# A change to a kernel

A Trainium2 kernel in raw Bass. Each change is traced through the code before it is run; then its result is given, and at the end why.

## The inputs

The reference program's inputs, by name, type and shape:

~~~text
L0_attn_hidden_states: float32 [8, 512, 512]
L0_attn_w_q: float32 [512, 512]
L0_attn_w_kv: float32 [64, 512]
L0_attn_w_proj: float32 [512, 512]
L0_attn_b_proj: float32 [512]
L0_ffn_gate_w: float32 [32, 512]
L0_ffn_gate_bias: float32 [32]
L0_ffn_fc1_w: float32 [256, 512]
L0_ffn_fc2_w: float32 [512, 256]
L0_ffn_w1: float32 [32, 256, 256]
L0_ffn_w2: float32 [32, 256, 256]
L0_ffn_shared_up_w: float32 [1024, 512]
L0_ffn_shared_down_w: float32 [512, 1024]
~~~

## The kernel

This version passes the check below. Parts that the changes do not touch are left out, as marked.

~~~python
import numpy as np
import concourse.bass as bass
from concourse import mybir
from contextlib import ExitStack
F32 = mybir.dt.float32
F32R = mybir.dt.float32r
U32 = mybir.dt.uint32
I32 = mybir.dt.int32
ALU = mybir.AluOpType
ACT = mybir.ActivationFunctionType
AX = mybir.AxisListType
P = 128
B, S, D = 8, 512, 512
T = B * S
TB = S // P
G = T // P
KC = D // P
NH, HD = 16, 32
LAT, INTER, E = 256, 256, 32
NG, GE = 4, 8
# ... lines 21 to 25 left out
FG = LAT + E
# ... lines 27 to 33 left out
WIDTHS = dict(ident=P, tri=P, mask=S, cosq=S, sinq=S, cosk=S, sink=S, token=G, earlier=NG * NG, tile=9, lane=1, spare=1)
# ... lines 35 to 43 left out
def at(i, per, n):
    return i * per + (BASE + n)
def three(pe, out, lhs, rhs, first, last):
    (lh, ll), (rh, rl) = lhs, rhs
    pe.matmul(out, ll, rh, start=first, stop=False)
    pe.matmul(out, lh, rl, start=False, stop=False)
    return pe.matmul(out, lh, rh, start=False, stop=last)
# ... lines 51 to 68 left out
def front(nc, x, consts, fc1g, xnt_hi, xnt_lo, xh, xlo, rows, cst, logits, spare, weights):
    with ExitStack() as ctx:
        def sb(name, shape, dt=F32):
            return ctx.enter_context(nc.sbuf_tensor(name, shape, dt))
        def sem(name):
            return ctx.enter_context(nc.semaphore(name))
        R = 2
        ident = cst[:, COL["ident"]]
        wst = spare[:, 0:KC * FG].rearrange("p (c n) -> p c n", c=KC)
        whi = sb("f_whi", [P, KC, FG], F32R)
        wlo = sb("f_wlo", [P, KC, FG], F32R)
        xt = [sb(f"f_xt{u}", [P, TB, D]) for u in range(R)]
        hi, lo = [sb("f_hi", [P, KC, S], F32R), xh], [sb("f_lo", [P, KC, S], F32R), xlo]
# ... lines 82 to 89 left out
        pt = [ctx.enter_context(nc.psum_tensor(f"f_pt{c}", [P, S], F32)) for c in range(KC)]
        pf = [ctx.enter_context(nc.psum_tensor(f"f_pf{i}", [P, S], F32)) for i in range(TB)]
# ... lines 92 to 114 left out
        def first(i):
# ... lines 116 to 119 left out
        def _(sp):
            for s_ in xnt_saved:
                sp.sem_inc(s_, 16 * BASE)
            def load(i, u):
                if not first(i):
# ... lines 125 to 132 left out
            def store_halves(i, u):
# ... lines 134 to 136 left out
                for half_of, to in ((hi, xnt_hi), (lo, xnt_lo)):
                    sp.dma_start(to[bass.ds(group(i, u), 1)].rearrange("a p c s -> (a p) c s"),
# ... lines 139 to 144 left out
        def _(act):
# ... lines 146 to 150 left out
            act.dma_start(ident, consts[:, COL["ident"]]).then_inc(ident_in, 16)
            act.dma_start(cst[:, P:NCONST], consts[:, P:NCONST]).then_inc(cst_in, 16)
            act.wait_ge(w_in, 16)
            nc.scalar.activation(whi[:, :, :], wst[:, :, :], ACT.Copy).then_inc(whi_made, 1)
# ... lines 155 to 157 left out
            def high(i, u):
                act.wait_ge(xnt_done, after(i, u, TB, TB))
                if not first(i):
                    act.wait_ge(xnt_saved[u % R], stored(i, u - R))
                act.wait_ge(fc_done, after(i, u - R, TB, TB))
                for c in range(KC):
                    nc.scalar.activation(hi[u % R][:, c, :], pt[c][:, :], ACT.Copy).then_inc(hi_made, 1)
            def latent(i, u):
                if not first(i):
                    act.wait_ge(xl_saved[u % R], xl_stored(i, u - R))
                act.wait_ge(lg_made, after(i, u - R, TB, TB))
                for t in range(TB):
                    act.wait_ge(fc_done, after(i, u, TB, t + 1))
                    nc.scalar.activation(xl[u % R][:, t, :], pf[t][:, 0:FG], ACT.Copy).then_inc(xl_made, 1)
# ... lines 172 to 174 left out
            def high_pieces(i, u):
                for k in range(*PIECES_OF[i * R + u]):
                    act.wait_ge(piece_in[k % UNDER_WAY], 16 * (k // UNDER_WAY + 1))
                    nc.scalar.activation(part(2, PIECES[k]), part(1, PIECES[k]), ACT.Copy).then_inc(piece_hi_made, 1)
# ... lines 179 to 186 left out
        def _(pe):
# ... lines 188 to 190 left out
            def turn(i, u):
                pe.wait_ge(lo_made, after(i, u, KC, 0))
                for t in range(TB):
                    pe.wait_ge(xn_made, after(i, u, TB, t + 1))
                    for c in range(KC):
                        mm = pe.transpose(pt[c][:, t * P:(t + 1) * P], xn[:, t, c * P:(c + 1) * P], ident)
                    mm.then_inc(xnt_done, 1)
            def multiply(i, u):
                if first(i) and u == 0:
                    pe.wait_ge(wlo_made, 1)
                pe.wait_ge(lo_made, after(i, u, KC, KC))
                for t in range(TB):
                    pe.wait_ge(xl_made, after(i, u - 1, TB, t + 1))
                    for c in range(KC):
                        tok = slice(t * P, (t + 1) * P)
                        mm = three(pe, pf[t][:, 0:FG], (hi[u % R][:, c, tok], lo[u % R][:, c, tok]),
                                   (whi[:, c, :], wlo[:, c, :]), c == 0, c == KC - 1)
                    mm.then_inc(fc_done, 1)
            in_a_row(((1, turn), (2, multiply)), B, R)
        @block.vector
        def _(dve):
# ... lines 212 to 241 left out
            def low(i, u):
                dve.wait_ge(fc_done, after(i, u - R, TB, TB))
                if not first(i):
                    dve.wait_ge(xnt_saved[u % R], stored(i, u - R))
                for c in range(KC):
                    dve.wait_ge(hi_made, after(i, u, KC, c + 1))
                    nc.vector.tensor_tensor(lo[u % R][:, c, :], pt[c][:, :], hi[u % R][:, c, :].bitcast(F32),
# ... lines 249 to 255 left out
            nc.vector.tensor_tensor(wlo[:, :, :], wst[:, :, :], whi[:, :, :].bitcast(F32), ALU.subtract).then_inc(wlo_made, 1)
# ... lines 257 to 266 left out
COUNT_SLOT, RANK_SLOTS = 8, (10, 11)
class Routing:
    def __init__(self, nc, sb, sem, bias, logits, rows, slots_sb, pads_sb, empty, xs, experts_dram, shifts_dram, cst,
# ... lines 270 to 273 left out
        self.bank = one_bank
# ... lines 275 to 311 left out
    def save_tables(self, sp):
        sp.wait_ge(self.expert_made, 1)
        for at_, of in ((EXPERT_AT, self.expert_i), (DUE_AT, self.due_i)):
            sp.dma_start(self.experts_dram[at_:at_ + 3 * P].rearrange("(p q) -> p q", p=P), of).then_inc(self.expert_saved, 16)
# ... lines 316 to 325 left out
    def exponentials(self, act):
# ... lines 327 to 329 left out
        nc.scalar.activation(self.ones_r[:, :], self.ones, ACT.Copy).then_inc(self.rounded, 1)
        nc.scalar.activation(self.tri_r[:, :], self.cst[:, COL["tri"]], ACT.Copy).then_inc(self.rounded, 1)
    def blocks(self, a):
        return a.rearrange("p (b r) e -> p b r e", r=SHIFT_BLOCK)
    def count_tokens(self, pe):
# ... lines 335 to 337 left out
        out = self.bank[:, 0:NBLOCK * E].rearrange("p (b e) -> p b e", e=E)
# ... lines 339 to 341 left out
    def rank(self, pe, h):
# ... lines 343 to 345 left out
        out = self.bank.rearrange("p (b r e) -> p b r e", r=SHIFT_BLOCK, e=E)
# ... lines 347 to 362 left out
    def add_groups(self, dve):
# ... lines 364 to 367 left out
        first, second = biased.rearrange("p g (n e) -> p (g n) e", e=GE), None
        large, small = self.large, self.small
        while n:
            to = [a[:, 0:G * NG * n].rearrange("p (m e) -> p m e", e=n) for a in (large, small)]
            lower, upper = first[:, :, 0:n], first[:, :, n:2 * n]
            if second is None:
                nc.vector.tensor_tensor(to[0], lower, upper, ALU.max)
                link(nc.vector.tensor_tensor(to[1], lower, upper, ALU.min))
            else:
                between = other[:, :, :].rearrange(flat)[:, 0:G * NG * n].rearrange("p (m e) -> p m e", e=n)
                nc.vector.tensor_tensor(to[0], lower, upper, ALU.max)
                nc.vector.tensor_tensor(between, lower, upper, ALU.min)
                link(nc.vector.tensor_tensor(to[1], second[:, :, 0:n], second[:, :, n:2 * n], ALU.max))
                link(nc.vector.tensor_tensor(to[1], between, to[1], ALU.max))
            first, second = to
# ... lines 383 to 386 left out
        link(nc.vector.tensor_tensor(self.first_g, first.rearrange("p m e -> p (m e)"), second.rearrange("p m e -> p (m e)"), ALU.add))
# ... lines 388 to 392 left out
        earlier = (self.cst[:, COL["earlier"]].rearrange("p (a b) -> p a b", a=NG).unsqueeze(1)
                   .broadcast_to([P, G, NG, NG]))
# ... lines 395 to 404 left out
    def find_largest(self, dve):
        for g in range(G):
            last = self.nc.vector.max(self.top8[:, g, :], self.biased[:, g, :])
        self.link(dve, last)
    def mark_largest(self, dve, h):
        for g in range(h * G // 2, (h + 1) * G // 2):
            last = self.nc.vector.match_replace(out=self.other[:, g, :], in_to_replace=self.top8[:, g, :],
                                                in_values=self.biased[:, g, :], imm_value=BIG)
        self.link(dve, last)
# ... lines 414 to 437 left out
    def lay_out(self, dve):
        nc, link = self.nc, lambda ins: self.link(dve, ins)
        for z in self.tiles:
            last = nc.vector.memset(z[:, 0:16], 0.0)
        dve.wait_ge(self.counted, 1)
        link(nc.vector.tensor_copy(self.count, self.bank[:, (NBLOCK - 1) * E:NBLOCK * E]))
# ... lines 444 to 453 left out
    def place(self, dve, h):
# ... lines 455 to 459 left out
        link(nc.vector.tensor_tensor(self.value, self.bank.rearrange("p (g e) -> p g e", e=E),
# ... lines 461 to 463 left out
        for g in range(G // 2):
            last = nc.vector.max(self.top8[:, h * G // 2 + g, :], self.value[:, g, :])
        link(last)
# ... lines 467 to 483 left out
                                     cst[:, COL["tile"]].unsqueeze(2).broadcast_to([P, 9, E]), ALU.is_le))
        link(nc.vector.tensor_reduce(expert_f, self.owner, AX.X, ALU.add))
        link(nc.vector.tensor_scalar(expert_f, expert_f, float(E - 1), None, ALU.min))
        link(nc.vector.tensor_copy(self.expert_i, expert_f[:, 0:3]))
        for n in range(2):
            link(nc.vector.tensor_tensor(due_f[:, 3 * n:3 * n + 3], expert_f[:, 0:3], expert_f[:, 3 * n + 3:3 * n + 6], ALU.subtract))
            link(nc.vector.tensor_scalar(due_f[:, 3 * n:3 * n + 3], due_f[:, 3 * n:3 * n + 3], 2.0, float(E << n), ALU.is_ge, ALU.mult))
        link(nc.vector.tensor_tensor(due_f[:, 0:3], due_f[:, 0:3], due_f[:, 3:6], ALU.add))
        link(nc.vector.tensor_tensor(self.due_i, due_f[:, 0:3], expert_f[:, 0:3], ALU.add))
        link(nc.vector.tensor_scalar(self.shift_i, self.expert_i, 1, HALF_SUMS.bit_length() - 1,
                                     ALU.bitwise_and, ALU.logical_shift_left))
        link(nc.vector.tensor_copy(self.shift_f, self.shift_i))
        nc.vector.tensor_copy(self.end_i, self.end).then_inc(self.expert_made, 1)
NSLOT = NH + 2
PACE = (B - 1) * NH * TB // (G // 2)
HC = NH // KC
SHALF = S // 2
ROWS = [3, 2, 1, 0]
QR = HC + 1
SPC = [0, 128, 384, 768]
NSP = 10 * P
PROJ_AT = 13
PTC = {0: (0, 0), 1: (512, 128), 3: (896, 384), 2: (1024, 256)}
def q_slot(n):
    return (n - 1) * HC
Q_AT = {q_slot(n): n for n in range(1, KC)}
U_ORDER = []
for _s in range(NH):
    U_ORDER.append(f"up{_s}")
# ... lines 513 to 518 stand in the diff
U_AT = {n: k for k, n in enumerate(U_ORDER)}
def middle(nc, sems, x, bproj, xnt_hi, xnt_lo, xh, xlo, rows, wq, wkv, wproj, wup, wdown, cst, slots_sb, pads_sb, empty, xs, sums, partial,
           logits, biased, picked, ot_flat, bias, experts_dram, shifts_dram, wproj_dram):
    with ExitStack() as ctx:
        def sb(name, shape, dt=F32):
            return ctx.enter_context(nc.sbuf_tensor(name, shape, dt))
        def sem(name):
            return sems.enter_context(nc.semaphore(name))
        def pb(name):
            return ctx.enter_context(nc.psum_tensor(name, [P, S], F32))
        ident = cst[:, COL["ident"]]
        mask = cst[:, COL["mask"]]
        tables = {"q": (cst[:, COL["cosq"]], cst[:, COL["sinq"]]), "k": (cst[:, COL["cosk"]], cst[:, COL["sink"]])}
        (wkv_hi, wkv_lo), (down_hi, down_lo) = [[w.rearrange("p (c n) -> p c n", c=c) for w in pair]
                                                for pair, c in ((wkv, KC), (wdown, SC))]
        (wq_hi, wq_lo), (up_hi, up_lo) = [[w.rearrange("p (n c m) -> p n c m", c=KC, m=P) for w in pair] for pair in (wq, wup)]
        proj_raw, proj_hi, proj_lo = wproj
        kv = sb("m_kv", [P, S])
        with ExitStack() as over:
            q = over.enter_context(nc.sbuf_tensor("m_q", [P, S], F32))
        qlo = sb("m_qlo", [P, S], F32R)
        rot = sb("m_rot", [P, S])
        qhi = sb("m_qhi", [P, S], F32R)
        qs = sb("m_qs", [96, QR, S], F32R)
        ks = sb("m_ks", [96, S], F32R)
        vals = sb("m_vals", [P, TB, HD])
        sc = sb("m_sc", [P, 2, NSP])
        low = sb("m_low", [P, 2, TB])
        total = sb("m_total", [P, 2, TB])
        inv = sb("m_inv", [P, 2, TB])
        ot = ot_flat[:, :].rearrange("p (c s) -> p c s", c=KC)
        with ExitStack() as over:
            pt = over.enter_context(nc.sbuf_tensor("m_pt", [P, HC, NSP], F32))
        sb("m_first", [P, HC * NSP - 2 * KC * S])
        oh, ol = (sb(f"m_o{n}", [P, KC, S], F32R) for n in ("h", "l"))
        relu = sb("m_relu", [P, SHALF])
        sq = sb("m_sq", [P, SHALF])
        sq_parts = sb("m_sq_parts", [P, 2, 2, SHALF], F32R)
        sqhi, sqlo = sq_parts[:, 0, :, :], sq_parts[:, 1, :, :]
        res = sb("m_res", [P, TB, D])
        bp = sb("m_bp", [P, D])
        row = [sb(f"m_row{u}", [P, ROW]) for u in range(2)]
        psS = [pb(f"m_psS{i}") for i in range(2)]
# ... lines 562 to 567 stand in the diff
        qk_copied, hi_made = sem("m_qk_copied"), sem("m_hi_made")
        exp_done, relu_made, sqhi_made = sem("m_exp_done"), sem("m_relu_made"), sem("m_sqhi_made")
        ta_out, tb_out, o_out = sem("m_ta_out"), sem("m_tb_out"), sem("m_o_out")
        rot_step, rotated, lo_made, v_made = sem("m_rot_step"), sem("m_rotated"), sem("m_lo_made"), sem("m_v_made")
        s_out, inv_made, scaled = sem("m_s_out"), sem("m_inv_made"), sem("m_scaled")
        sq_made, sqlo_made, res_made, y_out = sem("m_sq_made"), sem("m_sqlo_made"), sem("m_res_made"), sem("m_y_out")
        xh_in, xlo_in, bp_in, res_in = sem("m_xh_in"), sem("m_xlo_in"), sem("m_bp_in"), sem("m_res_in")
        qs_in = [[sem(f"m_qs_in{u}_{j}") for j in range(HC)] for u in range(2)]
        saved = sem("m_saved")
        row_in = [sem(f"m_row_in{u}") for u in range(2)]
        sent = [sem(f"m_sent{u}") for u in range(2)]
        zeroed = sem("m_zeroed")
        pads_sent = sem("m_pads_sent")
        proj_in, proj_hi_made, proj_lo_made = sem("m_proj_in"), sem("m_proj_hi_made"), sem("m_proj_lo_made")
        oh_made, ol_made = sem("m_oh_made"), sem("m_ol_made")
        routing = Routing(nc, sb, sem, bias, logits, rows, slots_sb, pads_sb, empty, xs, experts_dram, shifts_dram, cst,
                          ot_flat[:, :], biased, picked[:, 0, :, :], picked[:, 1, :, :], [r[:, :] for r in row], psO[:, :])
        all_sent, tables_saved = sem("m_all_sent"), sem("m_tables_saved")
        NQ = 3 * 16
        def stacked(b, c):
            return b * (2 * NQ) + (16 * BASE + NQ * (c // 2 + c % 2))
        def queries_before(b, name):
            c = int(name[1:])
            return before(b if c else b + 1, c)
        def before(b, c):
            return (b, c - 1) if c else (b - 1, KC - 1)
        def sp_program(sp):
            def load_tokens(b, h):
                tok = slice(h * SHALF, (h + 1) * SHALF)
                for to, src, landed in ((xh, xnt_hi, xh_in), (xlo, xnt_lo, xlo_in)):
                    sp.dma_start(to[:, :, tok].bitcast(F32),
                                 src[bass.ds(b, 1)].rearrange("a p c s -> (a p) c s")[:, :, tok]).then_inc(landed, 16)
            def stack(b, c, turn):
                sp.wait_ge(hi_made, at(turn, NQK, QK_AT[f"q{c}"] + 1))
                sp.sem_inc(sp_passed, 1)
                def move(j, k, src):
                    sp.dma_start(qs[k * HD:(k + 1) * HD, (b * NH + c * HC + j) % QR, :].bitcast(F32),
                                 src[j * HD:(j + 1) * HD, :].bitcast(F32)).then_inc(qs_in[c % 2][j], 16)
                for j in range(HC):
                    if b * NH + c * HC + j >= QR:
                        sp.wait_ge(s_done, at(b, NH * TB, TB * (c * HC + j + 1 - QR)))
                    move(j, 0, qhi)
                    move(j, 1, qhi)
                    if j == 0:
                        sp.wait_ge(lo_made, at(turn, NQK, QK_AT[f"q{c}"] + 1))
                    move(j, 2, qlo)
            for j in range(HC):
# ... lines 615 to 619 left out
            def turn(b, last):
# ... lines 621 to 628 left out
                if not last:
                    sp.wait_ge(u_done, at(b, NU, U_AT["q3"] + 1))
# ... lines 631 to 634 left out
                if not last:
                    sp.wait_ge(u_done, at(b, NU, U_AT["up15"] + 1))
# ... lines 637 to 672 left out
                                       empty[:, 0:LAT].unsqueeze(1).broadcast_to([P, 2, LAT])).then_inc(zeroed, 16)
                pool.wait_ge(row_in[g % 2], 16 * (g // 2 + 1))
                pool.sem_inc(pool_passed, 1)
                for k in range(TOPK):
                    scatter(g, k)
                    if k == TOPK // 2 - 1 and g + 1 < G:
                        if g >= 1:
                            pool.wait_ge(sent[(g + 1) % 2], 16 * TOPK * ((g + 1) // 2))
                        load(g + 1)
                fill(g)
            for u in range(2):
                pool.wait_ge(sent[u], 16 * TOPK * G // 2)
            pool.wait_ge(pads_sent, 16 * G)
            pool.wait_ge(zeroed, 16 * len(sums) * (1 + G // 2))
            pool.sem_inc(all_sent, 1)
        def act_program(act, load_first_rows):
            for s_ in (exp_done, relu_made, sqhi_made, ta_out, tb_out, o_out):
                act.sem_inc(s_, BASE)
            act.sem_inc(qk_copied, BASE - 2)
            act.sem_inc(hi_made, BASE - 2)
            act.sem_inc(saved, 16 * BASE)
            def copy_out(b, name):
                act.wait_ge(u_done, at(b, NU, U_AT[name] + 1))
                if name == "kv":
                    act.wait_ge(v_made, at(b, 1, 0))
                    act.wait_ge(lo_made, at(b, NQK, QK_AT["kv"] + 1 - NQK))
                else:
                    bb, cc = queries_before(b, name)
# ... lines 701 to 707 stand in the diff
                    act.wait_ge(s_done, at(b, NH * TB, NH * TB))
                    nc.scalar.activation(ks[:, :], kv[0:96, :], ACT.Copy).then_inc(hi_made, 1)
                else:
                    c = int(name[1:])
                    bb, cc = before(b if c else b + 1, c)
                    for j in range(HC):
                        act.wait_ge(qs_in[cc % 2][j], stacked(bb, cc))
                    nc.scalar.activation(qhi[:, :], q[:, :], ACT.Copy).then_inc(hi_made, 1)
            routing.exponentials(act)
            for name in ("q0", "kv"):
                copy_out(-1, name)
            for name in ("q0", "kv"):
                high(-1, name)
            def batch(b, first):
                def exps(h, i):
                    k = h * TB + ROWS.index(i)
                    act.wait_ge(s_out, at(b, NH * TB, k + 1))
                    if i == ROWS[0]:
                        act.wait_ge(inv_made, at(b, NH, h - 1))
                    cols = sc[:, h % 2, SPC[i]:SPC[i] + (i + 1) * P]
                    nc.scalar.activation(cols, cols, ACT.Exp, bias=low[:, h % 2, i:i + 1], scale=-1.0,
                                         accum_out=total[:, h % 2, i:i + 1]).then_inc(exp_done, 1)
                def tb(h):
                    act.wait_ge(t_done, at(b, 3 * NH, 3 * h + 2))
                    nc.scalar.activation(pt[:, h % HC, 512:1024], psT[1][:, :], ACT.Copy).then_inc(tb_out, 1)
                def ta(h, c):
                    act.wait_ge(t_done, at(b, 3 * NH, 3 * h + (1 if c == 0 else 3)))
                    if c == 0:
# ... lines 736 to 742 stand in the diff
                    if first and c == 1:
                        act.wait_ge(routing.tagged_saved, 16)
                    if c == KC - 1:
                        for k in range(c):
                            nc.scalar.activation(oh[:, k, :], ot[:, k, :], ACT.Copy).then_inc(oh_made, 1)
                        act.sem_inc(o_out, 1)
                        nc.scalar.activation(oh[:, c, :], psO[:, :], ACT.Copy).then_inc(oh_made, 1)
                        return
                    nc.scalar.activation(ot[:, c, :], psO[:, :], ACT.Copy).then_inc(o_out, 1)
                def shared(s):
                    act.wait_ge(u_done, at(b, NU, U_AT[f"up{s}"] + 1))
                    act.wait_ge(sq_made, at(b, NH, s))
                    act.wait_ge(sqhi_made, at(b, NH, s))
                    nc.scalar.activation(relu[:, :], psU[:, 0:SHALF], ACT.Relu).then_inc(relu_made, 1)
                    act.wait_ge(relu_made, at(b, NH, s + 1))
                    act.wait_ge(y_step, at(b, NH, s - 1))
                    nc.scalar.activation(sqhi[:, s % 2, :], relu[:, :], ACT.Square).then_inc(sqhi_made, 1)
                for s in range(NSLOT):
                    t = s - 1
                    if s < NH:
                        for i in ROWS:
                            exps(s, i)
                    if s == 2 and not first:
                        store(b - 1, 1, at(b, 8, 0))
                    if 0 <= t < NH:
                        ta(t, 0)
                    if s < NH:
                        shared(s)
                    if s > HC and s % HC == 1:
                        keep(s // HC - 1)
                    if first and PROJ_AT <= s < PROJ_AT + KC:
                        act.wait_ge(proj_in, 16)
                        c = s - PROJ_AT
                        nc.scalar.activation(proj_hi[:, c, :], proj_raw[:, c, :], ACT.Copy).then_inc(proj_hi_made, 1)
                    if s - 2 in Q_AT:
# ... lines 778 to 786 stand in the diff
                    high(b, "q0")
                    high(b, "kv")
                else:
                    act.wait_ge(all_sent, 1)
                    load_first_rows(act)
                store(b, 0, at(b, 8, 6))
            def store(b, half, added):
                act.wait_ge(y_out, added)
                act.dma_start(partial[bass.ds(b * S + half * SHALF, SHALF), :].rearrange("(i p) d -> p i d", p=P),
                              res[:, 2 * half:2 * half + 2, :]).then_inc(saved, 16)
            for b in range(B):
                batch(b, b == 0)
            store(B - 1, 1, at(B, 8, 0))
        def dve_program(dve):
            dve.sem_inc(rot_step, BASE - 2 * 3)
            dve.sem_inc(rotated, BASE - 2)
            dve.sem_inc(lo_made, BASE - 2)
            dve.sem_inc(v_made, BASE - 1)
            for s_ in (s_out, inv_made, scaled, sq_made, sqlo_made, res_made, y_out):
                dve.sem_inc(s_, BASE)
            def rotate(b, name, parts=(0, 1)):
                n = QK_AT[name]
                x_ = kv[0:96, :] if name == "kv" else q[:, :]
                r_ = rot[0:96, :] if name == "kv" else rot[:, :]
                cos, sin = (a[0:96, :] if name == "kv" else a for a in tables["k" if name == "kv" else "q"])
                if 0 in parts:
                    dve.wait_ge(qk_copied, at(b, NQK, n + 1))
                    dve.wait_ge(rotated, at(b, NQK, n))
                    dve.sem_inc(dve_passed, 1)
                    nc.vector.stream_shuffle(r_, x_, [(i + HD // 2) % HD for i in range(HD)]).then_inc(rot_step, 1)
                    dve.wait_ge(rot_step, at(b, 3 * NQK, 3 * n + 1))
                    nc.vector.tensor_tensor(x_, x_, cos, ALU.mult).then_inc(rot_step, 1)
                if 1 in parts:
                    nc.vector.tensor_tensor(r_, r_, sin, ALU.mult).then_inc(rot_step, 1)
                    dve.wait_ge(rot_step, at(b, 3 * NQK, 3 * n + 3))
                    nc.vector.tensor_tensor(x_, x_, r_, ALU.add).then_inc(rotated, 1)
            def low_part(b, name):
                dve.wait_ge(hi_made, at(b, NQK, QK_AT[name] + 1))
                dve.wait_ge(rotated, at(b, NQK, QK_AT[name] + 1))
                if name == "kv":
                    nc.vector.tensor_tensor(ks[HD:2 * HD, :], kv[HD:2 * HD, :], ks[HD:2 * HD, :].bitcast(F32),
                                            ALU.subtract).then_inc(lo_made, 1)
                else:
                    c = int(name[1:])
                    bb, cc = before(b if c else b + 1, c)
                    for j in range(HC):
                        dve.wait_ge(qs_in[cc % 2][j], stacked(bb, cc))
                    nc.vector.tensor_tensor(qlo[:, :], q[:, :], qhi[:, :].bitcast(F32), ALU.subtract).then_inc(lo_made, 1)
            def place_values(b):
                dve.wait_ge(u_done, at(b, NU, U_AT["vt"] + 1))
                dve.wait_ge(pv_done, at(b, KC, KC))
                nc.vector.tensor_copy(vals[:, :, :],
                                      psU[:, :].rearrange("p (t n) -> p t n", n=P)[:, :, 3 * HD:4 * HD]
                                      ).then_inc(v_made, 1)
            routing.sigmoid(dve)
            routing.add_groups(dve)
            for name in ("q0", "kv"):
                rotate(-1, name)
            for name in ("q0", "kv"):
                low_part(-1, name)
            place_values(-1)
            def batch(b, first):
                def mask_and_min(h, i):
# ... lines 850 to 857 left out
                    nc.vector.tensor_tensor_reduce(out=sc[:, h % 2, SPC[i]:SPC[i] + n], in0=psS[k % 2][:, 0:n],
                                                   in1=mask[:, S - n:S], scale=1.0, scalar=3.0e38, op0=ALU.add,
                                                   op1=ALU.min, accum_out=low[:, h % 2, i:i + 1]).then_inc(s_out, 1)
                def scale(h):
# ... lines 862 to 864 left out
                    for i in range(TB):
                        cols = sc[:, h % 2, SPC[i]:SPC[i] + (i + 1) * P]
                        last = nc.vector.tensor_scalar(cols, cols, inv[:, h % 2, i:i + 1], None, ALU.mult)
                    last.then_inc(scaled, 1)
                def shared(s):
                    dve.wait_ge(relu_made, at(b, NH, s + 1))
# ... lines 871 to 877 left out
                for s in range(NSLOT):
# ... lines 879 to 883 left out
                    if s - 1 in Q_AT:
                        rotate(b, f"q{Q_AT[s - 1]}", (0,))
# ... lines 886 to 888 left out
                    if s in (0, 1) and not first:
# ... lines 890 to 893 left out
                    if s - 2 in Q_AT:
                        rotate(b, f"q{Q_AT[s - 2]}", (1,))
                    if s < NH:
                        scale(s)
                    if s - 2 in Q_AT:
                        low_part(b, f"q{Q_AT[s - 2]}")
                    if first and PROJ_AT < s <= PROJ_AT + KC:
# ... lines 901 to 904 left out
                    if first:
# ... lines 906 to 916 left out
                        if s == COUNT_SLOT:
                            routing.lay_out(dve)
                        if s in RANK_SLOTS:
                            routing.place(dve, RANK_SLOTS.index(s))
# ... lines 921 to 925 left out
                for c in range(KC):
                    dve.wait_ge(oh_made, b * KC + c + 1)
                    nc.vector.tensor_tensor(ol[:, c, :], psO[:, :] if c == KC - 1 else ot[:, c, :], oh[:, c, :].bitcast(F32),
                                            ALU.subtract).then_inc(ol_made, 1)
                if b < B - 1:
                    rotate(b, "q0")
                    low_part(b, "q0")
                    rotate(b, "kv")
                    low_part(b, "kv")
                add_result(b, 4)
                add_result(b, 5)
                if b < B - 1:
                    place_values(b)
            def add_bias(b, i):
                dve.wait_ge(res_in, b * 16 + 16)
                if b == 0:
                    dve.wait_ge(bp_in, 16)
                nc.vector.tensor_tensor(res[:, i, :], res[:, i, :], bp[:, :], ALU.add).then_inc(res_made, 1)
            def add_result(b, n):
                k, i = n % 8 // 2, n % 2
                if k < 2:
                    dve.wait_ge(y_step, at(b, NH, 8 * k + 8))
                    dve.wait_ge(res_made, at(b, TB, TB))
                else:
                    dve.wait_ge(y_done, at(b, 4, n // 8 * 4 + 2 * k + i - 3))
                    dve.wait_ge(y_out, at(b, 8, n - 3))
                r_ = res[:, 2 * (k % 2) + i, :]
                nc.vector.tensor_tensor(r_, psY[i][:, :], r_, ALU.add).then_inc(y_out, 1)
            for b in range(B):
                batch(b, b == 0)
            add_result(B, -2)
            add_result(B, -1)
        def pe_program(pe):
            for s_ in (s_done, t_done, pv_done, y_step, y_done):
# ... lines 960 to 980 stand in the diff
                project(b, f"q{n}", wq_hi[:, n, :, :], wq_lo[:, n, :, :])
            def turn_values(b):
                bank_free(b, "vt")
                pe.wait_ge(rotated, at(b, NQK, QK_AT["kv"] + 1))
                for i in range(TB):
                    mm = pe.transpose(psU[:, i * P:(i + 1) * P], kv[:, i * P:(i + 1) * P], ident)
                mm.then_inc(u_done, 1)
            queries(-1, 0)
            project(-1, "kv", wkv_hi, wkv_lo)
            turn_values(-1)
            def batch(b, first):
                def up(s):
                    tok = slice(s // 8 * SHALF, (s // 8 + 1) * SHALF)
                    bank_free(b, f"up{s}")
                    for c in range(KC):
                        mm = three(pe, psU[:, 0:SHALF], (up_hi[:, s % 8, c, :], up_lo[:, s % 8, c, :]),
                                   (xh[:, c, tok], xlo[:, c, tok]), c == 0, c == KC - 1)
                    mm.then_inc(u_done, 1)
                def down(s):
                    pe.wait_ge(sqhi_made, at(b, NH, s + 1))
                    pe.wait_ge(sqlo_made, at(b, NH, s + 1))
                    if s % 8 == 0:
                        pe.wait_ge(y_out, at(b, 8, s // 8 * 2))
                    for i in range(2):
                        tok = slice(i * P, (i + 1) * P)
                        mm = three(pe, psY[i][:, :], (sqhi[:, s % 2, tok], sqlo[:, s % 2, tok]),
                                   (down_hi[:, s % 8, :], down_lo[:, s % 8, :]), s % 8 == 0, s % 8 == 7)
                    mm.then_inc(y_step, 1)
                def scores(h, i):
                    k = h * TB + ROWS.index(i)
                    c = h // HC
                    if i == ROWS[0]:
                        pe.wait_ge(qs_in[c % 2][h % HC], stacked(b, c))
                        if h == 0:
                            pe.wait_ge(lo_made, at(b, NQK, 0))
                            pe.wait_ge(hi_made, at(b, NQK, 0))
                    pe.wait_ge(s_out, at(b, NH * TB, k - 1))
                    n = max((i + 1) * P, 2 * P)
                    pe.matmul(psS[k % 2][:, 0:n], qs[:, (b * NH + h) % QR, i * P:(i + 1) * P], ks[:, 0:n],
                              start=True, stop=True).then_inc(s_done, 1)
                def transposes(h, g):
                    if g == 0:
                        pe.wait_ge(scaled, at(b, NH, h + 1))
                        pe.wait_ge(ta_out, at(b, 2 * NH, 2 * h))
# ... lines 1025 to 1038 stand in the diff
                    for j in key_tiles:
                        if j == 0:
                            pe.wait_ge(ta_out, at(b, 2 * NH, 2 * last + 1))
                            pe.wait_ge(o_out, at(b, KC, c))
                            if b == 0 and c == 1:
                                pe.wait_ge(routing.count_read, 1)
                            if b == 0 and c == 2:
                                pe.wait_ge(routing.rank_read, 2)
                            if c == 0:
                                pe.wait_ge(v_made, at(b, 1, 0))
                                if b > 0:
                                    pe.wait_ge(ol_made, b * KC)
                        elif j == 1:
                            pe.wait_ge(tb_out, at(b, NH, last + 1))
                        elif j == 2:
                            pe.wait_ge(ta_out, at(b, 2 * NH, 2 * last + 2))
                        first, query = PTC[j]
                        for n in range(HC):
                            mm = pe.matmul(psO[n * HD:(n + 1) * HD, query:S], vals[:, j, :], pt[:, n, first:first + S - query],
                                           start=(j == 0), stop=(j == 2), tile_position=(0, n * HD))
                    if j == 2:
                        mm.then_inc(pv_done, 1)
                for s in range(NSLOT):
                    t = s - 1
                    if s < NH:
                        scores(s, ROWS[0])
                        scores(s, ROWS[1])
                    if s >= 2:
                        down(s - 2)
                    if s in (0, 1) and not first:
                        attention_result(b, 2 + s - 4)
                    if s < NH:
                        scores(s, ROWS[2])
                        scores(s, ROWS[3])
                    if 0 <= t < NH:
                        transposes(t, 0)
                    if s > HC and s % HC == 1:
                        values(s // HC - 1, (0, 1, 3, 2))
                    if s < NH:
# ... lines 1078 to 1086 stand in the diff
                    if first and s in RANK_SLOTS:
                        pe.wait_ge(o_out, at(b, KC, 2))
                        routing.rank(pe, RANK_SLOTS.index(s))
                if b < B - 1:
                    queries(b, 0)
                    project(b, "kv", wkv_hi, wkv_lo)
                pe.wait_ge(ol_made, (b + 1) * KC)
                if first:
                    pe.wait_ge(proj_lo_made, KC)
                attention_result(b, 0)
                attention_result(b, 1)
                if b < B - 1:
                    turn_values(b)
            def attention_result(b, n):
                pe.wait_ge(y_out, at(b, 8, n // 4 * 8 + n % 4 + 3))
                tok = slice(n % 4 * P, (n % 4 + 1) * P)
                for c in range(KC):
                    mm = three(pe, psY[n % 2][:, :], (oh[:, c, tok], ol[:, c, tok]), (proj_hi[:, c, :], proj_lo[:, c, :]), c == 0, c == KC - 1)
                mm.then_inc(y_done, 1)
            for b in range(B):
                batch(b, b == 0)
            attention_result(B, -2)
            attention_result(B, -1)
        ends = dict(u_done=(u_done, BASE - 3 + NU * (B - 1) + U_AT["up15"] + 4), q_done=(u_done, BASE - 3 + NU * (B - 1) + U_AT["q3"] + 4),
                    values_done=(pv_done, at(B - 1, KC, KC)), tables_saved=(tables_saved, 1), copied=(o_out, at(B - 1, KC, KC)),
                    masked=(s_out, at(B - 1, NH * TB, NH * TB)), added=(y_out, at(B - 1, 8, 8)),
                    saved=(saved, 16 * (BASE + 2 * B)), results=(y_done, at(B - 1, 4, 4)))
        return sp_program, pool_program, act_program, dve_program, pe_program, ends
NR = 16
# ... lines 1116 to 1121 left out
def experts(nc, sems, ends, w1, w2, fc2, cst, experts_dram, shifts_dram, xs, both_sums, sums, partial, out):
    with ExitStack() as ctx:
        def sb(name, shape, dt=F32):
            return ctx.enter_context(nc.sbuf_tensor(name, shape, dt))
        def sem(name):
            return sems.enter_context(nc.semaphore(name))
        def pb(name):
            return ctx.enter_context(nc.psum_tensor(name, [P, S], F32))
        ident = cst[:, COL["ident"]]
# ... lines 1131 to 1157 left out
        xt_made, ht_made, relu_made, y_made = sem("e_xt_made"), sem("e_ht_made"), sem("e_relu_made"), sem("e_y_made")
# ... lines 1159 to 1171 left out
        def first(i, u, n):
            return isinstance(i, int) and i * PER + u < n
        def load_rows(act, i, u):
            if not first(i, u, NR):
# ... lines 1176 to 1230 left out
        def act_program(act):
# ... lines 1232 to 1239 left out
            def turned_x(i, u):
                if u in FC2_AT:
                    act.wait_ge(fc2_in, 16)
                    c = FC2_AT.index(u)
                    nc.scalar.activation(fc2_hi[:, c, :], fc2_raw[:, c, :], ACT.Copy).then_inc(fc2_hi_made, 1)
                act.wait_ge(x_turned, num(i, u, 1))
                act.wait_ge(h_done, num(i, u, -1))
                nc.scalar.activation(xt[u % 2][:, :], psX[u % 2][:, 0:LAT], ACT.Copy).then_inc(xt_made, 1)
            def copy_w1(i, u):
# ... lines 1249 to 1251 left out
                nc.scalar.activation(w1_of[u % 2][:, :], w_f[:, bass.ds(e * (2 * W), W)], ACT.Copy).then_inc(w1_copied, 1)
            def square(i, u):
                act.wait_ge(relu_made, num(i, u, 1))
# ... lines 1255 to 1257 left out
            def high(g):
# ... lines 1259 to 1261 left out
                nc.scalar.activation(yhi[g % 2][:, :], psX[g % 2][:, 0:LAT], ACT.Copy).then_inc(yhi_made, 1)
# ... lines 1263 to 1271 left out
        def dve_program(dve):
            for s_ in (relu_made, y_made):
# ... lines 1274 to 1278 left out
            def rectify(i, u):
# ... lines 1280 to 1286 left out
                nc.vector.tensor_scalar(relu[u % 2][:, :], psH[u % 2][:, 0:INTER], 0.0, None, ALU.max).then_inc(relu_made, 1)
            def weigh(i, u):
                packed = dve.value_load(table[0:1, bass.ds(i * PER + (DUE_AT + u), 1)], min_val=0, max_val=4 * E - 1)
                e = packed % E
                if not first(i, u, NY):
                    landed(dve, i, u - NY)
                for n, two_on in ((2, packed // E % 2), (3, packed // (2 * E))):
                    if not first(i, u, n + FLIGHT):
                        dve.wait_ge(added[(u - n) % FLIGHT], two_on * 16 + 16 * ((u - n) // FLIGHT))
                    elif u >= n:
# ... lines 1297 to 1329 left out
        def pool_program(pool):
            def add(i, u):
                pool.wait_ge(y_made, num(i, u, 1))
                pool.wait_ge(where_made, num(i, u, 1))
                if not first(i, u, FLIGHT):
# ... lines 1335 to 1344 left out
        def pe_program(pe):
# ... lines 1346 to 1349 left out
            def turn_x(i, u):
                pe.wait_ge(row_in[u % NR], i * (16 * PER // NR) + 16 * (u // NR + 1))
                for c in range(LC):
                    mm = pe.transpose(psX[u % 2][:, c * P:(c + 1) * P], row[u % NR][:, c * P:(c + 1) * P], ident)
                mm.then_inc(x_turned, 1)
# ... lines 1355 to 1357 left out
            def hidden(i, u):
                pe.wait_ge(xt_made, num(i, u, 1))
                pe.wait_ge(w1_copied, num(i, u, 1))
                pe.wait_ge(relu_made, num(i, u, -1))
                for k in range(IC):
                    for c in range(LC):
                        mm = pe.matmul(psH[u % 2][:, k * P:(k + 1) * P], w1_of[u % 2][:, c * INTER + k * P:c * INTER + (k + 1) * P],
                                       xt[u % 2][:, c * P:(c + 1) * P], start=(c == 0), stop=(c == LC - 1))
                mm.then_inc(h_done, 1)
            def result(i, u):
                if first(i, u, 1):
# ... lines 1369 to 1372 left out
                for c in range(IC):
                    mm = pe.matmul(psY[u % 2][:, 0:LAT], ht[u % 2][:, c * P:(c + 1) * P],
                                   w_f[:, bass.ds(e * (2 * W) + (W + c * LAT), LAT)], start=(c == 0), stop=(c == IC - 1))
                mm.then_inc(y_done, 1)
            in_a_row(((2, load_expert), (0, turn_x), (1, hidden), (2, result)), SLOT_TILES, PER)
            def turn(g):
# ... lines 1379 to 1383 left out
                for c in range(LC):
                    mm = pe.transpose(psX[g % 2][:, c * P:(c + 1) * P], total[g % 2][:, c * P:(c + 1) * P], ident)
                mm.then_inc(turned, 1)
            def multiply(g):
# ... lines 1388 to 1394 left out
                for c in range(LC):
                    tok = slice(c * P, (c + 1) * P)
                    mm = three(pe, psY[g % 2][:, :], (yhi[g % 2][:, tok], ylo[g % 2][:, tok]),
                               (fc2_hi[:, c, :], fc2_lo[:, c, :]), c == 0, c == LC - 1)
                mm.then_inc(done, 1)
# ... lines 1400 to 1405 left out
def constant_table():
    c = np.zeros((P, NCONST), np.float32)
    p = np.arange(P)
    c[:, COL["ident"]] = np.eye(P)
# ... lines 1410 to 1431 left out
def build(nc, x, w_fc1_gate, gate_bias, wq, wkv, wproj, bproj, wup, wdown, w1, w2, wfc2, consts, out):
# ... lines 1433 to 1441 left out
    with ExitStack() as ctx:
        cst = ctx.enter_context(nc.sbuf_tensor("cst", [P, NCONST], F32))
        sems = ctx.enter_context(ExitStack())
        with ExitStack() as inner:
            def sb(name, shape, dt=F32):
                return inner.enter_context(nc.sbuf_tensor(name, shape, dt))
# ... lines 1448 to 1461 left out
            xh, xlo = (sb(n, [P, KC, S], F32R) for n in ("xh", "xlo"))
            ot = sb("ot", [P, KC * S])
            logits, biased = (proj_raw[:, 2 * n:2 * n + 2, :].rearrange("p c n -> p (c n)").rearrange("p (g e) -> p g e", e=E) for n in range(2))
            front(nc, x, consts, w_fc1_gate, xnt_hi, xnt_lo, xh, xlo, rows, cst, logits,
                  front_spare[:, :, :].rearrange("p c n -> p (c n)"), {n: (w, raw[n], *halves[n]) for n, w in named})
            attention = middle(nc, sems, x, bproj, xnt_hi, xnt_lo, xh, xlo, rows, halves["wq"], halves["wkv"], (proj_raw, proj_hi, proj_lo), halves["wup"], halves["wdown"],
# ... lines 1468 to 1497 left out
def kernel(L0_attn_hidden_states, L0_attn_w_q, L0_attn_w_kv, L0_attn_w_proj, L0_attn_b_proj, L0_ffn_gate_w,
# ... lines 1499 to 1504 left out
    kv = a(L0_attn_w_kv)
    arrays = {
# ... lines 1507 to 1510 left out
        "wkv": columns(np.concatenate([kv[:HD], kv[:HD], kv[:HD], kv[HD:]], 0).T, KC),
# ... lines 1512 to 1526 left out
~~~

## The check

Each version is built for the chip and then run in the instruction-level simulator with its race detector on. The run must end, and the outputs must be finite and agree with the reference within bounds. A version can fail by a data race, a semaphore race, a deadlock, NaN or inf, wrong values, a read of memory that it has not written, or a refusal by the build. The simulator fills memory that was never written with NaN and refuses most reads of bytes that still belong to an earlier tile.

## Change 1, to the kernel above

~~~diff
--- before.py
+++ after.py
@@ -513,6 +513,7 @@
     if _s in Q_AT:
         U_ORDER.append(f"q{Q_AT[_s]}")
 U_ORDER += ["q0", "kv", "vt"]
+U_Q_SLOTS = [q_slot(n) for n in range(2, KC)]
 QK_AT = {"q1": 0, "q2": 1, "q3": 2, "q0": 3, "kv": 4}
 NQK = len(QK_AT)
 NU = len(U_ORDER)
@@ -562,6 +563,7 @@
         psT = [pb(f"m_psT{i}") for i in range(2)]
         psO, psU = pb("m_psO"), pb("m_psU")
         psY = [pb(f"m_psY{i}") for i in range(2)]
+        bank_of = {"q0": psS[0], "q1": psT[1], "q2": psU, "q3": psU, "kv": psU}
         dve_passed, pool_passed, sp_passed = sem("m_dve_passed"), sem("m_pool_passed"), sem("m_sp_passed")
         u_done, s_done, t_done, pv_done = sem("m_u_done"), sem("m_s_done"), sem("m_t_done"), sem("m_pv_done")
         y_step, y_done = sem("m_y_step"), sem("m_y_done")
@@ -701,7 +703,7 @@
                     for j in range(HC):
                         act.wait_ge(qs_in[cc % 2][j], stacked(bb, cc))
                     act.wait_ge(lo_made, at(b, NQK, QK_AT[name] if name in ("q2", "q3") else 0 if name == "q1" else QK_AT["q3"] + 1))
-                nc.scalar.activation((kv if name == "kv" else q)[:, :], psU[:, :], ACT.Copy).then_inc(qk_copied, 1)
+                nc.scalar.activation((kv if name == "kv" else q)[:, :], bank_of[name][:, :], ACT.Copy).then_inc(qk_copied, 1)
             def high(b, name):
                 act.wait_ge(rotated, at(b, NQK, QK_AT[name] + 1))
                 if name == "kv":
@@ -736,7 +738,8 @@
                         act.wait_ge(pv_done, at(b, KC, h // HC))
                         nc.scalar.activation(pt[:, h % HC, 0:512], psT[0][:, :], ACT.Copy).then_inc(ta_out, 1)
                     else:
-                        nc.scalar.activation(pt[:, h % HC, 1024:1280], psT[0][:, 0:256], ACT.Copy).then_inc(ta_out, 1)
+                        of = psT[0][:, 0:256] if h + 1 in U_Q_SLOTS else psU[:, 256:512]
+                        nc.scalar.activation(pt[:, h % HC, 1024:1280], of, ACT.Copy).then_inc(ta_out, 1)
                 def keep(c):
                     act.wait_ge(pv_done, at(b, KC, c + 1))
                     act.wait_ge(y_done, at(b, 4, 0))
@@ -778,9 +781,10 @@
                         high(b, f"q{Q_AT[s - 2]}")
                     if 0 <= t < NH:
                         tb(t)
-                        ta(t, 2)
                     if s in Q_AT:
                         copy_out(b, f"q{Q_AT[s]}")
+                    if 0 <= t < NH:
+                        ta(t, 2)
                 if b < B - 1:
                     copy_out(b, "q0")
                     copy_out(b, "kv")
@@ -960,21 +964,28 @@
                 pe.sem_inc(s_, BASE)
             pe.sem_inc(u_done, BASE - 3)
             def bank_free(b, name):
-                k = U_AT[name]
-                last, back = (U_ORDER[k - 1], 0) if k else (U_ORDER[-1], 1)
-                if last.startswith("up"):
-                    pe.wait_ge(relu_made, at(b, NH, int(last[2:]) + 1))
-                elif last == "vt":
-                    pe.wait_ge(v_made, at(b, 1, 1 - back))
+                if name == "q0":
+                    pe.wait_ge(s_out, at(b, NH * TB, NH * TB))
+                elif name == "q1":
+                    pe.wait_ge(tb_out, at(b, NH, 0))
+                elif name == "up0":
+                    pe.wait_ge(v_made, at(b, 1, 0))
+                elif name == "vt":
+                    pe.wait_ge(qk_copied, at(b, NQK, QK_AT["kv"] + 1))
+                elif name == "kv":
+                    pe.wait_ge(relu_made, at(b, NH, NH))
+                    pe.wait_ge(ta_out, at(b, 2 * NH, 2 * NH))
+                elif name.startswith("up") and int(name[2:]) - 1 in U_Q_SLOTS:
+                    pe.wait_ge(qk_copied, at(b, NQK, QK_AT[f"q{Q_AT[int(name[2:]) - 1]}"] + 1))
                 else:
-                    pe.wait_ge(qk_copied, at(b, NQK, QK_AT[last] + 1))
+                    pe.wait_ge(relu_made, at(b, NH, int(name[2:]) if name.startswith("up") else q_slot(int(name[1:])) + 1))
             def project(b, name, whi, wlo):
                 bank_free(b, name)
                 if name == "q0" and b >= 0:
                     pe.wait_ge(xh_in, b * 32 + 32)
                     pe.wait_ge(xlo_in, b * 32 + 32)
                 for c in range(KC):
-                    mm = three(pe, psU[:, :], (whi[:, c, :], wlo[:, c, :]), (xh[:, c, :], xlo[:, c, :]),
+                    mm = three(pe, bank_of[name][:, :], (whi[:, c, :], wlo[:, c, :]), (xh[:, c, :], xlo[:, c, :]),
                                c == 0, c == KC - 1)
                 mm.then_inc(u_done, 1)
             def queries(b, n):
@@ -1025,14 +1036,18 @@
                         todo = [(0, 0, i) for i in range(4)]
                     elif g == 1:
                         pe.wait_ge(tb_out, at(b, NH, h))
+                        if h == 0:
+                            pe.wait_ge(qk_copied, at(b, NQK, QK_AT["q1"] + 1))
                         todo = [(1, 1, i) for i in range(1, 4)] + [(1, 3, 3)]
-                    else:
+                    elif h + 1 in U_Q_SLOTS:
                         pe.wait_ge(ta_out, at(b, 2 * NH, 2 * h + 1))
                         todo = [(0, 2, i) for i in range(2, 4)]
+                    else:
+                        todo = [(2, 2, i) for i in range(2, 4)]
                     for bank, j, i in todo:
                         first, query = PTC[j]
-                        to = (first + i * P - query) % 512
-                        mm = pe.transpose(psT[bank][:, to:to + P], sc[:, h % 2, SPC[i] + j * P:SPC[i] + (j + 1) * P], ident)
+                        to = (first + i * P - query) % 512 + (256 if bank == 2 else 0)
+                        mm = pe.transpose((*psT, psU)[bank][:, to:to + P], sc[:, h % 2, SPC[i] + j * P:SPC[i] + (j + 1) * P], ident)
                     mm.then_inc(t_done, 1)
                 def values(c, key_tiles):
                     last = HC * c + HC - 1
@@ -1078,9 +1093,10 @@
                         up(s)
                     if 0 <= t < NH:
                         transposes(t, 1)
-                        transposes(t, 2)
                     if s in Q_AT:
                         queries(b, Q_AT[s])
+                    if 0 <= t < NH:
+                        transposes(t, 2)
                     if first and s == COUNT_SLOT:
                         pe.wait_ge(o_out, at(b, KC, 1))
                         routing.count_tokens(pe)
~~~

### Trace

1. The hunks, in order.
- `U_Q_SLOTS`: `q_slot(2), q_slot(3)` = [4, 8]; `Q_AT` = {0: 1, 4: 2, 8: 3}.
- `bank_of`: q0 goes to `psS[0]`, q1 to `psT[1]`; q2, q3 and kv stay in `psU`.
- `copy_out` reads `bank_of[name]`; semaphore `qk_copied`.
- `ta(h, 2)` reads `psT[0][:, 0:256]` for h = 3, 7, otherwise `psU[:, 256:512]`; semaphore `ta_out`.
- ScalarE slot order: `tb(t)`, `copy_out`, `ta(t, 2)`.
- `bank_free` is rewritten per name; `s_out`, `tb_out`, `v_made`, `qk_copied`, `relu_made`, `ta_out`.
- `project` writes `bank_of[name]`.
- `transposes`: g = 1, h = 0 gains a `qk_copied` wait; g = 2 keeps `psT[0]` and its `ta_out` wait for h = 3, 7, otherwise goes to `psU` with no wait.
- TensorE slot order: `up(s)`, `transposes(t, 1)`, `queries`, `transposes(t, 2)`.

2. Columns and legality. For j = 2, `PTC[2]` = (1024, 256). At i = 2: (1024 + 256 − 256) % 512 = 0, plus 256 gives 256. At i = 3: 128 + 256 = 384. The two transposes fill `psU[:, 256:512]`, exactly what `ta(h, 2)` copies, after `t_done` reaches 3h + 3. All new operands are fp32 PSUM written by TensorE and read by ScalarE. No tensor is added, so space is unchanged.

3. q0 in `psS[0]`. The write waits `s_out >= at(b, 64, 64)`, the count after the last `mask_and_min` of batch b. For b = −1 this is BASE, which VectorE posts at its start. Can the next score matmul, `scores(0, 3)` with k = 0, overwrite `psS[0]` before ScalarE has copied q0? It waits `hi_made >= at(b, NQK, 0)`. That count includes `high(q0)`, which waits `rotated`, and `rotate` waits `qk_copied` for q0. The chain covers the copy.

4. q1 in `psT[1]`. In slot 0 the write waits `tb_out >= at(b, NH, 0)`, so all 16 `tb` reads of the earlier batch are complete. The next writer is `transposes(0, 1)` in slot 1, which waits `qk_copied >= at(b, 5, 1)`. The semaphore starts at BASE − 2, the two opening copies bring it to BASE, and each batch adds five, so q1's copy makes 5b + BASE + 1. ScalarE issues that copy in its slot 0, needing `u_done` for q1 and older counts, so there is no cycle.

5. `bank_free` against the old chain, name by name.
- up0: `v_made >= b + BASE`, the old value; it covers VectorE's read in `place_values`.
- up1: `relu_made` count 1; the `qk_copied` wait goes, as q1 has left `psU`.
- q2 in slot 4: `relu_made` count 5; q3 in slot 8: count 9. Both write all 512 columns.
- up5 and up9: `qk_copied` counts 2 and 3, the copies of q2 and q3.
- kv: `relu_made` 16 and `ta_out` 32, the latter being `ta(15, 2)`; for b = −1 both are BASE.
- vt: `qk_copied` count 5, as before.
Each value is reached by a named increment.

6. Older reads of `psU[:, 256:512]`. `ta(h, 0)` brings `ta_out` to 2h + 1 and `ta(h, 2)` to 2h + 2. `transposes(h, 0)` waits `ta_out >= at(b, 2 * NH, 2 * h)`, which is `ta(h − 1, 2)`. In slot s that wait stands ahead of `up(s)`, `queries` and `transposes(s − 1, 2)` on TensorE. Slot 2: count 2, `ta(0, 2)` done before `up(2)`. Slot 4: count 6, `ta(2, 2)` done before q2 overwrites the upper half. Slot 16: count 30. `transposes(4, 2)` in slot 5 follows `up(5)`, which waited for the copy of q2. Every overwrite of the upper half follows its last reader.

7. Accumulation bits. `up(s)` opens with `start=first` and its twelve matmuls are consecutive. The Trainium skill, "TensorE: Matmul & The Clock Gate", states that matmuls start and end in program order, so a transpose never falls inside an open group in `psU`. A `first_mm` of a later `up` clears bits, not data.

8. The new order in slots 4 and 8. ScalarE runs `tb(3)`, `copy_out(q2)`, `ta(3, 2)`; TensorE runs `transposes(3, 1)`, q2, `transposes(3, 2)`. `copy_out(q2)` needs `u_done` for q2 and `stacked(b, 1)`. The last move of `stack(b, 1)` waits `s_done` count 4 × (4 + 3 + 1 − 5) = 12, heads 0 to 2, and `hi_made` for q1 comes from ScalarE's slot 2. `transposes(3, 2)` waits `ta_out` 7, issued earlier in the same ScalarE slot. Part of the SP `turn` body is left out. The printed waits all point backwards.

9. `transposes(s − 1, 2)` against `shared(s)`. Both touch `psU`, a [128, 512] fp32 tensor, 2 KiB per partition, one bank. In slot 1 of batch 0, TensorE runs `up(1)` and increments `u_done`. ScalarE's `shared(1)` waits that count, then runs `nc.scalar.activation(relu[:, :], psU[:, 0:SHALF], ACT.Relu)`. TensorE goes on to `transposes(0, 1)`, waiting `tb_out` count 0 and `qk_copied` count 1, both from ScalarE's slot 0 or earlier. It then reaches `todo = [(2, 2, i) for i in range(2, 4)]` with no wait. Does anything put the transposes after the Relu? `relu_made` count 2 is first awaited on TensorE by `up(2)`, one slot later. Does anything put the Relu after the transposes? `shared(1)` follows `ta(0, 0)`, which waits `t_done` count 1 only; count 3 is awaited by `ta(0, 2)`, after `shared(1)`. Neither direction is ordered.

10. The same pair in other slots. Slot 6: `transposes(5, 1)` waits `tb_out` 5, from ScalarE's slot 5, so `shared(6)` stays unordered with `transposes(5, 2)`. Slots 5, 9 and 13 add the waits of `values`, which name head s − 2 and so ScalarE's slot s − 1. Slots 4 and 8 use `psT[0]`. Slot 16 has no `up`, and `ta_out` 30 follows ScalarE's own wait on `relu_made` 16. The pair occurs in slots 1 to 15 except 4 and 8, thirteen times per batch.

11. Do disjoint columns save it? The write covers 256:512 and the read 0:256, on all 128 partitions. The Trainium skill, "PSUM — Partial Sum Buffer", states that two engines on one bank and quadrant collide whether they touch the same bytes or disjoint columns, that the colliding reader mostly gets wrong data, and that guards go by bank and quadrant, not by address. A TensorE write with a ScalarE read is among the pairings measured. The kernel is raw Bass, so only the printed waits separate them, and step 9 found none.

12. Weighing. The byte-level hazards of the moved q0, q1 and third transposes close in steps 3 to 6, and the printed waits form no cycle. The one fault left is the unordered TensorE write into `psU[:, 256:512]` beside ScalarE's Relu read of `psU[:, 0:256]`. The missing order is the same on every schedule and first arises in batch 0, slot 1. A detector that compared bytes alone would let it through, since the columns are disjoint; the check counts a PSUM bank conflict as a race. The forecast is a data race on the bank of `psU`.

Verdict before the run: it fails with a data race (chance of passing: 17 in 100).

### Result

The version failed with a data race.

~~~text
PsumBankConflict: PSUM bank conflict (core 0): Activation READ(m_psU) and the earlier PE WRITE(m_psU) both use PSUM bank 5, partitions 0-31, and nothing orders them: the earlier instruction is PE instruction #594 and engine Activation is only synchronized with PE instructions through #588.
Prior Instruction I-35478 :  PE Matmult out=[dt.float32@m_psU_set+384:[[512, 128], [1, 128]]] in=[dt.float32@cst_set:[[2875, 128], [1, 128]], dt.float32@m_sc_set+1024:[[2560, 128], [1, 128]]] start_tensor_calc=True stop_tensor_calc=True is_transpose=True tile_size=(128, 128) tile_position=(0, 0)  update:S[m_t_done]++1
Current Instruction I-6743 : ACT Activation wait:S[m_sqhi_made]>=17 out=[dt.float32@m_relu_set:[[256, 128], [1, 256]]] in=[dt.float32@m_psU_set:[[512, 128], [1, 256]], 0, 1, 0] func=ActivationFunctionType.Relu  update:S[m_relu_made]++1
~~~

## Trying a fix

Step 9 found it: PE #594, to `m_psU_set+384`, is the i = 3 transpose of `transposes(0, 2)`; Activation's read is the Relu of `shared(1)`, ordered only through PE #588. The transposes in `psU` must wait for that Relu, clamped for h = 15; this covers step 10's slots.

~~~diff
--- before.py
+++ after.py
@@ -1044,4 +1044,5 @@
                         todo = [(0, 2, i) for i in range(2, 4)]
                     else:
+                        pe.wait_ge(relu_made, at(b, NH, min(h + 2, NH)))
                         todo = [(2, 2, i) for i in range(2, 4)]
                     for bank, j, i in todo:
~~~

`relu_made` count h + 2 is posted by the Relu of `shared(h + 1)`, which ScalarE reaches before `ta(h, 2)` and which needs, of TensorE's work, only `up(h + 1)` and what is earlier, so no cycle forms. For h = 15 the clamp keeps the count at 16 instead of asking for the next batch. The remaining risk is a later conflict that this one hid, perhaps where the left-out start of `experts` reuses the bank of `psU`. Chance of passing: 85 in 100.

The patched version passed the check.

The pass confirms that waiting for `relu_made` orders the third transposes after the Relu in the simulator; the patched version was not run on a chip. It cures the fault and keeps the change whole, giving up the overlap of those transposes with the Relu. For h = 15 the wait adds no order, since `ta_out` 30 already implies it. Naming `shared(1)` and head 0 takes BASE as 16, which is not printed.

## Why change 1 failed

The rule comes from the Trainium skill, "PSUM — Partial Sum Buffer": two engines collide on one bank and quadrant even at disjoint columns.

In the passing kernel the third transposes used `psT[0]`, and every writer of `psU` went through `bank_free`.

By the skill page a chip would be harmed where the accesses overlap in time: `PSUM_COLLISION`, status 1004, wrong data read (not run).

The trace in hindsight. Steps 9 and 11 decided it.

Step 4 says of `qk_copied` that "each batch adds five"; the last batch adds three, since `copy_out` of q0 and kv stands under `if b < B - 1`. No wait count changes.

The result settles the doubt in step 12: for two engines in PSUM, the detector compares bank and quadrant, not bytes.

Step 8 rested partly on the left-out body of SP's `turn`. The patched version keeps `bank_of` and the new slot order, so its pass supports steps 3, 4 and 8, in the simulator only.

To carry over. When a change moves a TensorE write into unused columns of a PSUM tensor, list every ScalarE and VectorE access to that bank on the same 32-partition quadrants, in neighbouring slots as well as in the same one. Find for each the chain of program order and semaphore waits that orders it with the write, since disjoint columns give no protection.
